# A change to a kernel

A Trainium2 kernel in Tile for eight cores. Each change is traced through the code before it is run; then its result is given, and at the end why.

## The inputs

From the reference program:

~~~python
kernel_name = 'mk_adj_resnorm_d2_adj_r2_9b1f3f'
~~~

The reference program's inputs, by name, type and shape, before any split over the cores:

~~~text
x: bfloat16 [8, 1024, 256]
adj: bfloat16 [1024, 1024]
L0_gnn_W: bfloat16 [256, 256]
L0_gnn_a: bfloat16 [512, 1]
L0_gnn_beta: bfloat16 [1]
L1_gnn_w3_w: bfloat16 [256, 512]
L1_gnn_w3_b: bfloat16 [256]
L1_gnn_u3_w: bfloat16 [256, 256]
L1_gnn_u3_b: bfloat16 [256]
L1_gnn_w4_w: bfloat16 [256, 512]
L1_gnn_w4_b: bfloat16 [256]
L1_gnn_w5_w: bfloat16 [256, 512]
L1_gnn_w5_b: bfloat16 [256]
L1_gnn_u5_w: bfloat16 [256, 256]
L1_gnn_u5_b: bfloat16 [256]
~~~

## The kernel

This version passes the check below.

~~~python
from contextlib import ExitStack
import concourse.bass as bass
import concourse.tile as tile
from concourse import mybir
from concourse.kernels.custom_comms.operand import get_peer_info
from concourse.libnrt import ArmIdentity
from concourse.masks import make_identity
F32 = mybir.dt.float32
BF = mybir.dt.bfloat16
HF = mybir.dt.float16
AF = mybir.ActivationFunctionType
OP = mybir.AluOpType
ET = mybir.EngineType
P = 128
N = 1024
D = 256
T = 8
H = 512
EPS = 1e-5
LAST_CHUNKS = [(0, 256), (256, 256), (512, 256), (768, 256)]
def input_shard_spec():
    return {"x": (("core_a", "core_b", "hbm"), None, None)}
def kernel(tc, ins, outs):
    nc = tc.nc
    x = ins["x"][0]
    adj = ins["adj"]
    out = outs[0]
    groups = [list(range(8))]
    with (
        tc.sbuf_pool(name="const", bufs=1) as cst,
        tc.sbuf_pool(name="state", bufs=1) as st,
        tc.sbuf_pool(name="work", bufs=2) as wk,
        tc.sbuf_pool(name="att", bufs=3) as at,
        tc.sbuf_pool(name="small", bufs=6) as sm,
        tc.psum_pool(name="psb", bufs=2) as psB,
        tc.psum_pool(name="psa", bufs=1) as psA,
        tc.manual_schedule(engines={ET.PE, ET.DVE, ET.Activation, ET.Pool, ET.SP}),
        ExitStack() as stack,
    ):
        x_nat = cst.tile([P, T, D], BF, name="x_nat")
        xr = x.rearrange("(t p) d -> p t d", p=P)
        w_nat = cst.tile([P, 2, D], BF, name="w_nat")
        arow = cst.tile([P, 512], BF, name="arow")
        nc.sync.dma_start(out=w_nat[:], in_=ins["L0_gnn_W"].rearrange("(k p) f -> p k f", p=P))
        nc.sync.dma_start(out=arow[:], in_=ins["L0_gnn_a"].rearrange("f o -> o f").broadcast_to([P, 512]))
        nc.sync.dma_start(out=x_nat[:, 0:4], in_=xr[:, 0:4])
        nc.sync.dma_start(out=x_nat[:, 4:8], in_=xr[:, 4:8])
        adj_nat = [cst.tile([P, N], BF, name=f"adj{t}") for t in range(T)]
        nc.sync.dma_start(out=adj_nat[0][:], in_=adj[0:P, :])
        beta = cst.tile([P, 1], BF, name="beta")
        nc.sync.dma_start(out=beta[:], in_=ins["L0_gnn_beta"].rearrange("(o f) -> o f", o=1).broadcast_to([P, 1]))
        pid = nc.sync.partition_id()
        adj_own = cst.tile([P, N], BF, name="adj_own")
        nc.sync.dma_start(out=adj_own[:], in_=adj[bass.ds(pid * P, P), :])
        wraw = {}
        for nm, w in (("L1_gnn_w4_w", 512), ("L1_gnn_u3_w", 256), ("L1_gnn_w5_w", 512), ("L1_gnn_u5_w", 256), ("L1_gnn_w3_w", 512)):
            wraw[nm] = cst.tile([P, 2, w], BF, name="raw_" + nm)
        def load_adj(*ts):
            for t in ts:
                nc.sync.dma_start(out=adj_nat[t][:], in_=adj[t * P:(t + 1) * P, :])
        def load_w(*nms):
            for nm in nms:
                nc.sync.dma_start(out=wraw[nm][:], in_=ins[nm].rearrange("(o p) i -> p o i", p=P))
        load_adj(1)
        load_w("L1_gnn_w4_w", "L1_gnn_u3_w")
        load_adj(2)
        load_w("L1_gnn_w5_w", "L1_gnn_u5_w", "L1_gnn_w3_w")
        load_adj(3, 4, 5)
        braw = cst.tile([P, 5, 2], BF, name="braw")
        for k, nm in enumerate(("L1_gnn_w3_b", "L1_gnn_u3_b", "L1_gnn_w4_b", "L1_gnn_w5_b", "L1_gnn_u5_b")):
            nc.sync.dma_start(out=braw[:, k, :], in_=ins[nm].rearrange("(o p) -> p o", p=P))
        load_adj(6, 7)
        ident = cst.tile([P, P], BF, name="ident")
        make_identity(nc, ident[:])
        warm = cst.tile([P, H], BF, name="warm")
        nc.vector.memset(warm[:], 0.0)
        nhalf = cst.tile([P, 4], F32, name="nhalf")
        nc.vector.memset(nhalf[:], -0.5)
        nident = cst.tile([P, P], BF, name="nident")
        nc.vector.tensor_scalar(nident[:], ident[:], -1.0, None, OP.mult)
        betaf = cst.tile([P, 1], F32, name="betaf")
        dgb = cst.tile([P, P], BF, name="dgb")
        bias_r = cst.tile([P, 2], F32, name="bias_r")
        bias_z = cst.tile([P, 2], F32, name="bias_z")
        bias_h = cst.tile([P, 2], F32, name="bias_h")
        adjT_own = cst.tile([P, T, P], BF, name="adjT_own")
        adjT = cst.tile([P, T, T, P], BF, name="adjT")
        wT = {k: cst.tile([P, 2, D], BF, name="wT_" + k) for k in ("w4", "u3", "d3", "w5", "u5")}
        xT = cst.tile([P, 2, N], BF, name="xT")
        hext = cst.tile([P, T, D], BF, name="hext")
        s1 = cst.tile([P, T], F32, name="s1")
        s1_02 = cst.tile([P, T], F32, name="s1_02")
        s2b08 = cst.tile([P, N], HF, name="s2b08")
        s2b02 = cst.tile([P, N], HF, name="s2b02")
        hN = [st.tile([P, T, D], BF, name=f"hN{s}") for s in range(3)]
        hT = [st.tile([P, 2, N], BF, name=f"hT{s}") for s in range(3)]
        every = [st.tile([P, 7, w // P, D], BF, name=f"every{i}") for i, (_, w) in enumerate(LAST_CHUNKS)]
        wp = psB.tile([P, H], F32, tag="hp", name="wp")
        for q in range(9):
            nc.tensor.matmul(wp[:], warm[:, 0:P], warm[:], start=True, stop=True)
        wa = cst.tile([P, 2, 2], F32, name="wa")
        wa1 = cst.tile([P, 2], BF, name="wa1")
        wa2b = cst.tile([P, 2, P], BF, name="wa2b")
        for a in (1, 0):
            for k in range(2):
                scr = wk.tile([P, D], F32, name="scr")
                nc.vector.tensor_tensor_reduce(scr[:], w_nat[:, k, :], arow[:, a * D:(a + 1) * D], 1.0, 0.0, OP.mult, OP.add, wa[:, k, a:a + 1])
                if a:
                    nc.vector.tensor_copy(wa2b[:, k, :], wa[:, k, 1:2].broadcast_to([P, P]))
        nc.vector.tensor_copy(wa1[:], wa[:, :, 0])
        for c in range(2):
            px = psB.tile([P, 2, H], BF, tag="tr", name="px")
            for k in range(2):
                for q in range(4):
                    nc.tensor.transpose(px[:, k, q * P:(q + 1) * P], x_nat[:, 4 * c + q, k * P:(k + 1) * P], ident[:])
            nc.vector.tensor_copy(xT[:, 0, c * H:(c + 1) * H], px[:, 0, :])
            nc.scalar.copy(xT[:, 1, c * H:(c + 1) * H], px[:, 1, :])
        ps1 = psA.tile([P, T], F32, tag="acc11", name="ps1")
        for c in range(2):
            cs = slice(c * H, (c + 1) * H)
            p2 = psB.tile([P, H], F32, tag="hp", name="p2")
            for k in range(2):
                nc.tensor.matmul(p2[:], wa2b[:, k, :], xT[:, k, cs], start=k == 0, stop=k == 1)
            nc.vector.tensor_scalar(s2b08[:, cs], p2[:], 0.8, None, OP.mult)
            nc.scalar.mul(s2b02[:, cs], p2[:], 0.2)
            for t in range(4 * c, 4 * c + 4):
                for k in range(2):
                    nc.tensor.matmul(ps1[:, t:t + 1], xT[:, k, t * P:(t + 1) * P], wa1[:, k:k + 1], start=k == 0, stop=k == 1)
        nc.vector.tensor_copy(s1[:], ps1[:])
        nc.vector.tensor_scalar(s1_02[:], ps1[:], 0.2, None, OP.mult)
        def x_times_w(i):
            ph = psA.tile([P, 2, D], F32, tag=f"acc{i % 2}{i // 2 % 2}", name="ph")
            for q in range(2):
                for k in range(2):
                    nc.tensor.matmul(ph[:, q, :], xT[:, k, (2 * i + q) * P:(2 * i + q + 1) * P], w_nat[:, k, :], start=k == 0, stop=k == 1)
            nc.scalar.copy(hext[:, 2 * i:2 * i + 2, :], ph[:])
        x_times_w(0)
        x_times_w(1)
        pt = psB.tile([P, T, P], BF, tag="tr", name="pt")
        for mt in range(T):
            nc.tensor.transpose(pt[:, mt, :], adj_own[:, mt * P:(mt + 1) * P], ident[:])
        nc.scalar.copy(adjT_own[:], pt[:])
        agc = ExitStack()
        cc = agc.enter_context(tc.collective(replica_groups=groups, shared_outs=[adjT[:]], sems=1))
        (ag_sem,) = cc.sems
        ag_inc = cc.remote_dma_broadcast_einops(adjT[:], adjT_own[:], remote_sem=ag_sem, repeat="R p t n -> S p R t n")
        ag_cc = cc
        x_times_w(2)
        spec = {
            "w4": [("L1_gnn_w4_w", 0, 1), ("L1_gnn_w4_w", 1, 1)],
            "u3": [("L1_gnn_u3_w", 0, 1)],
            "w5": [("L1_gnn_w5_w", 0, 1), ("L1_gnn_w5_w", 1, 1)],
            "u5": [("L1_gnn_u5_w", 0, 1)],
            "d3": [("L1_gnn_w3_w", 0, 1), ("L1_gnn_w3_w", 1, 1), ("L1_gnn_w4_w", 0, -1), ("L1_gnn_w4_w", 1, -1)],
        }
        def weights(key, slot):
            pw = psA.tile([P, 2, D], F32, tag=slot, name="pw")
            terms = spec[key]
            for ik in range(2):
                for o in range(2):
                    for q, (nm, half, sg) in enumerate(terms):
                        nc.tensor.matmul(pw[:, ik, o * P:(o + 1) * P], wraw[nm][:, o, half * D + ik * P:half * D + (ik + 1) * P],
                                         ident[:] if sg > 0 else nident[:], start=q == 0, stop=q == len(terms) - 1)
            nc.scalar.copy(wT[key][:], pw[:])
        es, nmxs, pes, dens, rdgs, peTs, hps, ags, rss, nbs, parts = ({} for _ in range(11))
        def leaky(t):
            es[t] = at.tile([P, N], HF, name="lk")
            nc.vector.tensor_scalar(es[t][:], s2b08[:], s1[:, t:t + 1], s1_02[:, t:t + 1], OP.add, OP.max)
        def leaky_add(t):
            nc.vector.tensor_tensor(es[t][:], es[t][:], s2b02[:], OP.add)
        def masked(t):
            e = at.tile([P, N], F32, name="e", bufs=2)
            mx = sm.tile([P, 1], F32, name="mx")
            nc.vector.tensor_tensor_reduce(e[:], es[t][:], adj_nat[t][:], 1.0, -3.0e38, OP.mult, OP.max, mx[:])
            nmx = sm.tile([P, 1], F32, name="nmx")
            nc.gpsimd.tensor_scalar(nmx[:], mx[:], -1.0, None, OP.mult)
            pe = at.tile([P, N], BF, name="pe")
            den = sm.tile([P, 1], F32, name="den")
            nc.scalar.activation(pe[:], e[:], AF.Exp, bias=nmx[:], accum_out=den[:])
            pes[t], dens[t] = pe, den
        def normaliser(t):
            dg = at.tile([P, P], BF, name="dg")
            rden = sm.tile([P, 1], F32, name="rden")
            nc.vector.reciprocal(rden[:], dens[t][:])
            if t >= 3:
                keep_hT(t - 3)
            nc.vector.tensor_scalar(dg[:], ident[:], rden[:], None, OP.mult)
            rdgs[t] = dg
        def turn(t, tail=False):
            peT = at.tile([P, T, P], BF, name="peT")
            for c in range(2):
                ptr = psB.tile([P, 4, P], F32, tag="tr", name="ptr")
                for j in range(4):
                    nc.tensor.matmul(ptr[:, j, :], pes[t][:, (4 * c + j) * P:(4 * c + j + 1) * P], rdgs[t][:], start=True, stop=True)
                if tail and c:
                    nc.vector.tensor_copy(peT[:, 4 * c:4 * c + 4, :], ptr[:])
                else:
                    nc.scalar.copy(peT[:, 4 * c:4 * c + 4, :], ptr[:])
            peTs[t] = peT
        def attend(t):
            hp = psB.tile([P, D], F32, tag="hp", name="hp")
            nc.tensor.matmul(hp[:], dgb[:], hext[:, t, :], start=True, stop=False)
            for j in range(T):
                nc.tensor.matmul(hp[:], peTs[t][:, j, :], hext[:, j, :], start=False, stop=j == T - 1)
            hps[t] = hp
        def elu_parts(t):
            m = at.tile([P, D], BF, name="m")
            nc.scalar.activation(m[:], hps[t][:], AF.Relu, scale=-1.0)
            ex = at.tile([P, D], BF, name="ex")
            nc.scalar.activation(ex[:], m[:], AF.Exp, scale=-1.0)
            parts[t] = (m, ex)
        def elu_sum(t, which):
            hp = hps[t]
            m, ex = parts[t]
            for q in which:
                nc.tensor.matmul(hp[:], ident[:], (x_nat[:, t, :], m[:], ex[:])[q], start=False, stop=q == 2, skip_group_check=True)
        def on_dve(t):
            return t % 2 == 1 or t >= 5
        def stats(t):
            ag = sm.tile([P, 1, 2], F32, name="ag")
            bn = sm.tile([P, 6], F32, name="bn")
            nc.vector.bn_stats(bn[:], hps[t][:])
            nc.vector.bn_aggr(ag[:, 0, :], bn[:])
            rs = rsqrt(nc, sm, ag, nhalf)
            rss[t], nbs[t] = rs, ag
        def norm_dve(t):
            nc.vector.tensor_scalar(hN[0][:, t, :], hps[t][:], nbs[t][:, 0, 0:1], rss[t][:, 0:1], OP.subtract, OP.mult)
        def norm(t):
            if on_dve(t):
                norm_dve(t)
            else:
                nb = sm.tile([P, 1], F32, name="nb")
                nc.gpsimd.tensor_scalar(nb[:], nbs[t][:, 0, 0:1], rss[t][:, 0:1], -1.0, OP.mult, OP.mult)
                nbs[t] = nb
                nc.scalar.activation(hN[0][:, t, :], hps[t][:], AF.Identity, bias=nbs[t][:], scale=rss[t][:, 0:1])
        pht = {}
        def turn_h(t):
            phT = psB.tile([P, 2, P], BF, tag="tr", name="phT")
            for k in range(2):
                nc.tensor.transpose(phT[:, k, :], hN[0][:, t, k * P:(k + 1) * P], ident[:])
            pht[t] = phT
        def keep_hT(t):
            nc.vector.tensor_copy(hT[0][:, :, t * P:(t + 1) * P], pht[t][:])
        acc = []
        def first_adj(t, cs=(0, 1)):
            if not acc:
                acc.extend(new_acc(psA))
            for c in cs:
                for k in range(2):
                    adj_mm(nc, acc, hN[0], adjT, t, k, c)
        leaky(0)
        for t in range(T):
            leaky_add(t)
            if t + 1 < T:
                leaky(t + 1)
            if t >= 2:
                elu_parts(t - 2)
            if t >= 1:
                normaliser(t - 1)
            if t >= 3:
                norm(t - 3)
            if t >= 1:
                turn(t - 1)
            if t >= 2:
                elu_sum(t - 2, (0, 1, 2))
            if t >= 5:
                first_adj(t - 5, (0,))
            masked(t)
            if t == 0:
                x_times_w(3)
                nc.gpsimd.tensor_copy(betaf[:], beta[:])
                nc.gpsimd.tensor_scalar(dgb[:], ident[:], betaf[:], None, OP.mult)
                weights("w4", "acc00")
            if t >= 2:
                stats(t - 2)
            if t == 1:
                weights("u3", "acc10")
                weights("w5", "acc01")
            if t == 2:
                weights("u5", "acc11")
            if t == 3:
                weights("d3", "acc00")
            if t == 4:
                nc.gpsimd.tensor_tensor(bias_z[:], braw[:, 0, :], braw[:, 1, :], OP.add)
                nc.gpsimd.tensor_tensor(bias_r[:], braw[:, 2, :], braw[:, 1, :], OP.add)
                nc.gpsimd.tensor_tensor(bias_h[:], braw[:, 3, :], braw[:, 4, :], OP.add)
                ag_cc.wait_inc(ag_sem, ag_inc, acquire=[adjT[:]])
                agc.close()
            if t >= 1:
                attend(t - 1)
            if t >= 3:
                turn_h(t - 3)
            if t >= 5:
                first_adj(t - 5, (1,))
        elu_parts(6)
        normaliser(7)
        turn(7, True)
        norm_dve(5)
        elu_sum(6, (0, 1, 2))
        turn_h(5)
        first_adj(3)
        attend(7)
        stats(6)
        keep_hT(5)
        first_adj(4, (0,))
        elu_parts(7)
        norm_dve(6)
        elu_sum(7, (0, 1))
        first_adj(4, (1,))
        elu_sum(7, (2,))
        stats(7)
        first_adj(5)
        turn_h(6)
        keep_hT(6)
        first_adj(6, (0,))
        norm_dve(7)
        turn_h(7)
        first_adj(6, (1,))
        first_adj(7)
        for ev in every:
            nc.gpsimd.memset(ev[:], 0.0)
        def new_aT():
            return [[wk.tile([P, H], BF, tag=f"aT{k}{c}", name=f"aT{k}{c}") for c in range(2)] for k in range(2)]
        aT = new_aT()
        evac(nc, aT, acc, 0)
        keep_hT(7)
        evac(nc, aT, acc, 1)
        fs = [slice(f * P, (f + 1) * P) for f in range(2)]
        class Chunk:
            def __init__(self, s, n0, w, a):
                self.s, self.n0, self.w, self.a = s, n0, w, a
                self.ns = slice(n0, n0 + w)
                self.last = s == 2
                if self.last:
                    self.hb = wk.tile([P, 2, w], BF, tag="hb", name="hb")
                    nc.gpsimd.tensor_tensor(self.hb[:], hT[2][:, :, self.ns], hT[0][:, :, self.ns], OP.add)
            def tiles(self, nm):
                w = self.w
                return [psB.tile([P, w], F32, tag=("tr", "hp")[f], name=f"{nm}{f}")[:] for f in range(2)]
            def mm(self, dst, key, src, start, stop, f):
                for k in range(2):
                    nc.tensor.matmul(dst[f], wT[key][:, k, fs[f]], src[k], start=start and k == 0, stop=stop and k == 1, skip_group_check=True)
            def u3(self):
                self.pr = self.tiles("pr")
                self.h = [hT[self.s][:, k, self.ns] for k in range(2)]
                for f in range(2):
                    self.mm(self.pr, "u3", self.h, True, False, f)
            def reset(self):
                w = self.w
                self.r, self.z, self.rh, self.hv, self.zh = (wk.tile([P, 2, w], BF, tag=nm, name=nm) for nm in ("r", "z", "rh", "hv", "zh"))
                for f in range(2):
                    self.mm(self.pr, "w4", self.a, False, True, f)
                    nc.scalar.activation(self.r[:, f, :], self.pr[f], AF.Sigmoid, bias=bias_r[:, f:f + 1])
                    nc.vector.tensor_tensor(self.rh[:, f, :], self.r[:, f, :], self.h[f], OP.mult)
                self.ph = self.tiles("ph")
                for f in range(2):
                    self.mm(self.ph, "w5", self.a, True, False, f)
            def update(self):
                for f in range(2):
                    self.mm(self.pr, "d3", self.a, False, True, f)
                    nc.scalar.activation(self.z[:, f, :], self.pr[f], AF.Sigmoid, bias=bias_z[:, f:f + 1])
                hfull = hT[self.s][:, :, self.ns]
                base = self.hb[:] if self.last else hfull
                nc.vector.tensor_tensor(self.zh[:], self.z[:], hfull, OP.mult)
                nc.vector.tensor_tensor(self.zh[:], base, self.zh[:], OP.subtract)
            def new_h(self):
                if self.last:
                    self.hn = wk.tile([P, 2, self.w], BF, tag="hn", name="hn")[:]
                else:
                    self.hn = hT[self.s + 1][:, :, self.ns]
                for f in range(2):
                    self.mm(self.ph, "u5", [self.rh[:, k, :] for k in range(2)], False, True, f)
                    nc.scalar.activation(self.hv[:, f, :], self.ph[f], AF.Tanh, bias=bias_h[:, f:f + 1])
                    nc.vector.tensor_tensor(self.hv[:, f, :], self.z[:, f, :], self.hv[:, f, :], OP.mult)
                    nc.vector.tensor_tensor(self.hn[:, f, :], self.hv[:, f, :], self.zh[:, f, :], OP.add)
            def back(self, pool, tag):
                nt = self.w // P
                self.pn = pool.tile([P, nt, D], BF, tag=tag, name="pn")
                for k in range(2):
                    for q in range(nt):
                        nc.tensor.transpose(self.pn[:, q, k * P:(k + 1) * P], self.hn[:, k, q * P:(q + 1) * P], ident[:])
                if not self.last:
                    nc.vector.tensor_copy(hN[self.s + 1][:, self.n0 // P:self.n0 // P + nt, :], self.pn[:])
            def finish(self, i):
                nt = self.w // P
                og = wk.tile([P, nt, D], BF, tag="og", name="og")
                ag = sm.tile([P, nt, 2], F32, tag="agl", name="agl")
                rs = rstd(nc, sm, [self.pn[:, q, :] for q in range(nt)], ag, nhalf)
                self.fin = (i, og, ag, rs)
            def send(self):
                i, og, ag, rs = self.fin
                for q in range(self.w // P):
                    nc.vector.tensor_scalar(og[:, q, :], self.pn[:, q, :], ag[:, q, 0:1], rs[:, q:q + 1], OP.subtract, OP.mult)
                gather(tc, nc, cc, i, og, every[i])
                rows = out[:, self.ns, :].rearrange("b (t p) d -> p b t d", p=P)
                nc.sync.dma_start(out=rows[:, 0], in_=og[:])
                for q in range(self.w // P):
                    nc.sync.dma_start(out=rows[:, 1:8, q], in_=every[i][:, :, q])
        for s in range(2):
            c0, c1 = (Chunk(s, c * H, H, [aT[k][c][:] for k in range(2)]) for c in range(2))
            c0.u3()
            c0.reset()
            c0.update()
            c0.new_h()
            c1.u3()
            c1.reset()
            c0.back(psA, "acc10")
            c1.update()
            c1.new_h()
            if s == 0:
                acc = new_acc(psA)
                for t in range(3):
                    for k in range(2):
                        for c in range(2):
                            adj_mm(nc, acc, hN[1], adjT, t, k, c)
                c1.back(psB, "tr")
                for k in range(2):
                    for c in range(2):
                        adj_mm(nc, acc, hN[1], adjT, 3, k, c)
                aT = new_aT()
                for c in range(2):
                    for t in range(4, 8):
                        for k in range(2):
                            adj_mm(nc, acc, hN[1], adjT, t, k, c)
                    evac(nc, aT, acc, c)
        cc = stack.enter_context(tc.collective(replica_groups=groups, shared_outs=[e[:] for e in every], sems=len(LAST_CHUNKS)))
        slots = ["acc00", "acc10", "acc01", "acc11"]
        la, aa, ch = {}, {}, {}
        def last_adj(j, ts):
            n0, w = LAST_CHUNKS[j]
            if j not in la:
                la[j] = psA.tile([P, 2, w], F32, tag=slots[j % 4], name="la")
            for k in range(2):
                for t in ts:
                    nc.tensor.matmul(la[j][:, k, :], hN[2][:, t, k * P:(k + 1) * P], adjT[:, n0 // P:(n0 + w) // P, t, :],
                                     start=t == 0 and k == 0, stop=t == T - 1, skip_group_check=True)
            if T - 1 in ts:
                a = wk.tile([P, 2, w], BF, tag="la", name="lasb")
                nc.scalar.copy(a[:, 0, :], la[j][:, 0, :])
                nc.vector.tensor_copy(a[:, 1, :], la[j][:, 1, :])
                ch[j] = Chunk(2, n0, w, [a[:, k, :] for k in range(2)])
        lo, hi = range(4), range(4, 8)
        last_adj(0, lo)
        last_adj(1, lo)
        c1.back(psB, "tr")
        last_adj(2, lo)
        last_adj(3, lo)
        last_adj(0, hi)
        last_adj(1, hi)
        ch[0].u3()
        ch[0].reset()
        ch[0].update()
        last_adj(2, hi)
        ch[0].new_h()
        ch[1].u3()
        ch[1].reset()
        ch[1].update()
        ch[0].back(psA, slots[0])
        ch[0].finish(0)
        last_adj(3, hi)
        ch[0].send()
        ch[1].new_h()
        ch[2].u3()
        ch[2].reset()
        ch[2].update()
        ch[1].back(psA, slots[1])
        ch[1].finish(1)
        ch[3].u3()
        ch[2].new_h()
        ch[1].send()
        ch[3].reset()
        ch[3].update()
        ch[2].back(psA, slots[2])
        ch[2].finish(2)
        ch[3].new_h()
        ch[2].send()
        ch[3].back(psA, slots[3])
        ch[3].finish(3)
        ch[3].send()
def new_acc(psA):
    return [[psA.tile([P, H], F32, tag=f"acc{k}{c}", name=f"acc{k}{c}") for c in range(2)] for k in range(2)]
def gather(tc, nc, cc, ci, og, ev):
    arms = [ArmIdentity(k, n=128) for k in range(128)]
    at = {a.logical: a for a in arms}
    def route(a):
        return get_peer_info(a.pa, at[a.logical - a.logical % 8].pa)
    for arm in tc.SwitchCoreId([ET.Pool], n=128):
        rank = arm.logical % 8
        if rank:
            to = route(arm)
            cc.remote_dma(ev[:, rank - 1], og[:], remote_sem=cc.sems[ci], pid=to.peer_pid, routing_id=to.peer_routing_id, dma_engine_mask=to.peer_dma_mask)
        else:
            total = sum(bin(route(at[arm.logical + r]).peer_dma_mask).count("1") for r in range(1, 8))
            cc.wait_entry_barrier(synchronizes=[ev[:]])
            cc.wait_inc(cc.sems[ci], total, acquire=[ev[:]])
def adj_mm(nc, acc, hn, adjT, t, k, c):
    nc.tensor.matmul(acc[k][c][:], hn[:, t, k * P:(k + 1) * P], adjT[:, 4 * c:4 * c + 4, t, :], start=t == 0, stop=t == T - 1)
def evac(nc, aT, acc, c):
    nc.scalar.copy(aT[0][c][:], acc[0][c][:])
    nc.vector.tensor_copy(aT[1][c][:], acc[1][c][:])
def rstd(nc, sm, srcs, ag, nhalf):
    n = len(srcs)
    bn = sm.tile([P, n, 6], F32, tag=f"bn{n}", name="bn")
    for q, src in enumerate(srcs):
        nc.vector.bn_stats(bn[:, q, :], src)
        nc.vector.bn_aggr(ag[:, q, :], bn[:, q, :])
    return rsqrt(nc, sm, ag, nhalf)
def rsqrt(nc, sm, ag, nhalf):
    n = ag.shape[1]
    ve = sm.tile([P, n], F32, tag=f"ve{n}", name="ve")
    nc.gpsimd.tensor_scalar(ve[:], ag[:, :, 1], EPS, None, OP.add)
    rs = sm.tile([P, n], F32, tag=f"rs{n}", name="rs")
    nc.gpsimd.tensor_tensor(rs[:], ve[:], nhalf[:, 0:n], OP.pow)
    return rs
~~~

## The check

Each version is built for the chip and then run in the instruction-level simulator with its race detector on. The run must end, and the outputs must be finite and agree with the reference within bounds. A version can fail by a data race, a semaphore race, a deadlock, NaN or inf, wrong values, a read of memory that it has not written, or a refusal by the build. The simulator fills memory that was never written with NaN and refuses most reads of bytes that still belong to an earlier tile. Tile gives a tile its slot at its first write; tiles of one tag take their slots in the order in which the code first writes them, while other ready work may be reordered; a deadlock over slots is found when the kernel is built.

## Change 1, to the kernel above

~~~diff
--- before.py
+++ after.py
@@ -79,6 +79,7 @@
         nident = cst.tile([P, P], BF, name="nident")
         nc.vector.tensor_scalar(nident[:], ident[:], -1.0, None, OP.mult)
         betaf = cst.tile([P, 1], F32, name="betaf")
+        sig = cst.tile([P, 1], F32, name="sig")
         dgb = cst.tile([P, P], BF, name="dgb")
         bias_r = cst.tile([P, 2], F32, name="bias_r")
         bias_z = cst.tile([P, 2], F32, name="bias_z")
@@ -263,8 +264,8 @@
                 turn(t - 1)
             if t >= 2:
                 elu_sum(t - 2, (0, 1, 2))
-            if t >= 5:
-                first_adj(t - 5, (0,))
+            if t >= 4:
+                first_adj(t - 4, (0,))
             masked(t)
             if t == 0:
                 x_times_w(3)
@@ -290,44 +291,11 @@
                 attend(t - 1)
             if t >= 3:
                 turn_h(t - 3)
-            if t >= 5:
-                first_adj(t - 5, (1,))
-        elu_parts(6)
-        normaliser(7)
-        turn(7, True)
-        norm_dve(5)
-        elu_sum(6, (0, 1, 2))
-        turn_h(5)
-        first_adj(3)
-        attend(7)
-        stats(6)
-        keep_hT(5)
-        first_adj(4, (0,))
-        elu_parts(7)
-        norm_dve(6)
-        elu_sum(7, (0, 1))
-        first_adj(4, (1,))
-        elu_sum(7, (2,))
-        stats(7)
-        first_adj(5)
-        turn_h(6)
-        keep_hT(6)
-        first_adj(6, (0,))
-        norm_dve(7)
-        turn_h(7)
-        first_adj(6, (1,))
-        first_adj(7)
-        for ev in every:
-            nc.gpsimd.memset(ev[:], 0.0)
-        def new_aT():
-            return [[wk.tile([P, H], BF, tag=f"aT{k}{c}", name=f"aT{k}{c}") for c in range(2)] for k in range(2)]
-        aT = new_aT()
-        evac(nc, aT, acc, 0)
-        keep_hT(7)
-        evac(nc, aT, acc, 1)
+            if t >= 4:
+                first_adj(t - 4, (1,))
         fs = [slice(f * P, (f + 1) * P) for f in range(2)]
         class Chunk:
-            def __init__(self, s, n0, w, a):
+            def __init__(self, s, n0, w, a=None):
                 self.s, self.n0, self.w, self.a = s, n0, w, a
                 self.ns = slice(n0, n0 + w)
                 self.last = s == 2
@@ -396,9 +364,45 @@
                 nc.sync.dma_start(out=rows[:, 0], in_=og[:])
                 for q in range(self.w // P):
                     nc.sync.dma_start(out=rows[:, 1:8, q], in_=every[i][:, :, q])
+        elu_parts(6)
+        normaliser(7)
+        norm_dve(5)
+        turn(7, True)
+        elu_sum(6, (0, 1, 2))
+        turn_h(5)
+        first_adj(4, (0,))
+        attend(7)
+        stats(6)
+        keep_hT(5)
+        elu_parts(7)
+        nc.scalar.activation(sig[:], nhalf[:, 0:1], AF.Sigmoid)
+        norm_dve(6)
+        first_adj(4, (1,))
+        first_adj(5)
+        elu_sum(7, (0, 1, 2))
+        turn_h(6)
+        stats(7)
+        keep_hT(6)
+        first_adj(6)
+        c0 = Chunk(0, 0, H)
+        c0.u3()
+        norm_dve(7)
+        turn_h(7)
+        first_adj(7)
+        for ev in every:
+            nc.gpsimd.memset(ev[:], 0.0)
+        def new_aT():
+            return [[wk.tile([P, H], BF, tag=f"aT{k}{c}", name=f"aT{k}{c}") for c in range(2)] for k in range(2)]
+        aT = new_aT()
+        evac(nc, aT, acc, 0)
+        keep_hT(7)
+        evac(nc, aT, acc, 1)
         for s in range(2):
-            c0, c1 = (Chunk(s, c * H, H, [aT[k][c][:] for k in range(2)]) for c in range(2))
-            c0.u3()
+            if s:
+                c0 = Chunk(s, 0, H)
+                c0.u3()
+            c1 = Chunk(s, H, H)
+            c0.a, c1.a = ([aT[k][c][:] for k in range(2)] for c in range(2))
             c0.reset()
             c0.update()
             c0.new_h()
~~~

### Trace

1. The diff, hunk by hunk.
 - `sig`: a new `[P, 1]` F32 tile in `cst`, 4 bytes per partition.
 - Loop, before `masked(t)`: `first_adj(t - 5, (0,))` from t=5 becomes `first_adj(t - 4, (0,))` from t=4. Touches banks `acc00`, `acc10`, tiles `hN[0]` and `adjT`.
 - Loop end: the c=1 half moves the same way; banks `acc01`, `acc11`.
 - The tail after the loop and `new_aT`/`evac` move below the class; `Chunk` gets `a=None`.
 - New tail: reordered calls, a Sigmoid into `sig`, and `c0 = Chunk(0, 0, H)` with `c0.u3()` before `norm_dve(7)`; tags `tr` and `hp`.
 - The s loop builds `c0` only for s=1, builds `c1` itself, and sets `.a` afterwards.

2. `sig`. The write is `nc.scalar.activation(sig[:], nhalf[:, 0:1], AF.Sigmoid)`. The input was filled by `nc.vector.memset(nhalf[:], -0.5)`, is SBUF F32, and the function is one already used in `reset`. Nobody reads `sig`. The Trainium skill's ScalarE page says a switch of table set costs a load, so this only moves that cost. Closed.

3. First trips of `first_adj`, on the `hN[0]` operand. `norm(t - 3)` runs for t>=3, ahead of `first_adj` in the iteration.
 - t=4: reads tile 0, normalised at t=3.
 - t=5: reads tile 1, normalised at t=4.
 - t=6: tile 2, normalised at t=5.
 - t=7: tile 3, normalised at t=6; `norm(4)` runs at t=7.
 Each slice is written one iteration earlier. That operand closes.

4. Accumulation. `start=t == 0, stop=t == T - 1` in `adj_mm`. Each `acc` tile is `[P, H]` F32 = 2048 bytes, one bank, so no other group's start clears its bits. Tiles 0 to 3 come in the loop, tiles 4, 5, 6, 7 in the tail, each for c=0 and c=1 once:
 - tile 4: `first_adj(4, (0,))`, then `first_adj(4, (1,))`;
 - 5, 6 and 7 whole.
 Count is 8 per bank, with tile 0 first and 7 last. Closed.

5. Slots of the `acc` tags, one buffer each. Is `acc00` free at t=4? Its last earlier user is `weights("d3", "acc00")` at t=3, evacuated by `nc.scalar.copy(wT[key][:], pw[:])`. `acc10` and `acc01` end with `u3` and `w5` at t=1, and `acc11` with `u5` at t=2. The tensors are traced before the new tiles, so the slot waits are satisfiable. Closed.

6. The `adjT` operand of the same matmuls. Who writes it, and what orders the read? The bytes come from `cc.remote_dma_broadcast_einops(adjT[:], adjT_own[:], remote_sem=ag_sem, ...)`: every core writes its own R slice into every other core's `adjT`. The arrival is made known locally only by
 `ag_cc.wait_inc(ag_sem, ag_inc, acquire=[adjT[:]])`,
 inside `if t == 4`.
 Iteration t=4 in written order: `leaky_add(4)`, `leaky(5)`, `elu_parts(2)`, `normaliser(3)`, `norm(1)`, `turn(3)`, `elu_sum(2, ...)`, `first_adj(0, (0,))`, `masked(4)`, `stats(2)`, then the `bias` adds, then the wait. So `first_adj(0, (0,))` comes before the wait.
 It executes, for k=0 and 1, c=0, a matmul with moving operand `adjT[:, 0:4, 0, :]`, the slices of ranks 0 to 3. On any core at least three of those four are written by other cores.

7. Can something else order that read after the remote writes? The PE queue is in `tc.manual_schedule(engines={ET.PE, ...})`, so the matmul stays in front of later PE work. The matmul's other dependencies are `hN[0]` tile 0 (local ACT), and the `acc` slots (local ACT copies). The local completion of this core's own broadcast, even if tracked as a write to `adjT`, says nothing of the seven other senders. No other line waits on `ag_sem`. In the earlier version the first reader was `first_adj(0, (0,))` at t=5, after the wait at t=4. This does not close: two matmuls read `adjT` with nothing ordering them after the incoming writes. The c=1 half, `first_adj(0, (1,))` at the end of t=4, comes after the wait and is ordered.

8. Which form does it take? The broadcast is issued before the attention loop, and the PE reaches these matmuls after four iterations of work, each with [P, 1024] Vector passes and Exp. The senders move 128 x 1024 bf16 each, 256 KiB per destination. By then the bytes have probably landed, so the values would be right but the read is unordered with remote DMA writes: a data race. If a sender is late, the read hits unwritten memory instead. The race stands on every schedule; the unwritten read only on some.

9. Tail, psB tags with two slots each. `tr`: `ptr` x2 of `turn(7)`, phT5, phT6, pr0, phT7, then ph0. phT6 is released by `keep_hT(6)` before phT7 is needed; phT5 by `keep_hT(5)` before pr0. ph0 needs the slot of phT7, released by `keep_hT(7)`, traced before `c0.reset()`. `hp`: hp6, hp7, pr1, ph1. pr1 takes hp6's slot, released at `norm_dve(6)`, traced before `c0.u3()`; ph1 takes hp7's after `norm_dve(7)`. No cycle.

10. Early `c0.u3()` reads `hT[0][:, k, 0:512]`, tiles 0 to 3. `keep_hT(t - 3)` in `normaliser(3)` to `normaliser(7)` covers 0 to 4. Written. `fs` and `wT["u3"]` exist by then. Closed.

11. The s loop. For s=0, `c0` exists with `pr` open; `c0.a, c1.a` are set from `aT` before `c0.reset()`, the first use of `a`. For s=1, `c0 = Chunk(1, 0, H)` follows the new `aT`. `norm_dve(5)` before `turn(7, True)` exchanges independent work: it reads hp5 and `stats(5)`, run at t=7. Closed.

12. Weighing: the tail reorder, the slots and the accumulation close. The unclosed place is the c=0 half of `first_adj(0)` at t=4, which reads `adjT` before `wait_inc(... acquire=[adjT[:]])`. It is unordered with writes by other cores on every schedule; an unwritten read is the possible alternative. The forecast is a data race on `adjT`.

Verdict before the run: it fails with a data race (chance of passing: 4 in 100).

### Result

The version failed with a data race.

~~~text
concourse.bass_interp.WorkerRaceCondition: Worker process crashed during simulation: 1 (exit code 1), 2 (exit code 1), 3 (exit code 1), 4 (exit code 1), 5 (exit code 1), 6 (exit code 1), 7 (exit code 1), 8 (exit code 1)
Worker 1 raised bass_rust.RaceCondition: Multi-core race on adjT_180: prior op issued by core 0, current op issued by core 0 (detected on core 0)
READ(adjT_180) without proper synchronization with prior op WRITE(adjT_180) that updates collective_0_88 to 2, but this READ only waited on collective_0_88 >= 0.
Prior Instruction I-302 :  PL RemoteDMABroadcastHostgenTriggerAnt wait:S[monotonic_255]>=R[Pool_monotonic_255_cnt] out=[dt.bfloat16@adjT_180_set:[[8192, 128], [1, 8192]]] in=[dt.bfloat16@adjT_own_179_set:[[1024, 128], [1, 1024]]] contiguous_bytes=2048 remote_sem=101 remote_sem_name=collective_0_88 local_sem_update=SyncUpdate(sync_type='semaphore', id=119, ant_name='DMAHOSTGEN1_88', update_mode='sem-add-imm', update_value=16, update_reg=None) src_stride_d=0 src_stride_i=262144 src_stride_j=0 dst_stride_s=2048 dst_stride_i=262144 dst_stride_j=0 dim_i=128 dim_j=1 dst_shared=False cce=0 cce_dtype= [cut]
Current Instruction I-563 :  PE Matmult wait:S[DMAHOSTGEN0_88]>=16 out=[dt.float32@acc00_559_set:[[512, 128], [1, 512]]] in=[dt.bfloat16@adjT_180_set:[[8192, 128], [1024, 4], [1, 128]], dt.bfloat16@hN0_192_set:[[2048, 128], [1, 128]]] start_tensor_calc=True stop_tensor_calc=False tile_size=(128, 128) tile_position=(0, 0) ldweights=False  layer=timed_kernel
Prior Instruction Traceback:
File "kernel.py", line 147, in kernel
ag_inc = cc.remote_dma_broadcast_einops(adjT[:], adjT_own[:], remote_sem=ag_sem, repeat="R p t n -> S p R t n")
~~~

## Trying a fix

Steps 6 and 7 hold: PE `Matmult` I-563, writing `acc00_559_set`, reads `adjT_180` having waited only on `collective_0_88` >= 0, whereas broadcast I-302 raises it to 2. The instruction dump is cut. The acquire must precede `first_adj(0, (0,))`, so it belongs in `t == 3`.

~~~diff
--- before.py
+++ after.py
@@ -282,10 +282,10 @@
             if t == 3:
                 weights("d3", "acc00")
+                ag_cc.wait_inc(ag_sem, ag_inc, acquire=[adjT[:]])
+                agc.close()
             if t == 4:
                 nc.gpsimd.tensor_tensor(bias_z[:], braw[:, 0, :], braw[:, 1, :], OP.add)
                 nc.gpsimd.tensor_tensor(bias_r[:], braw[:, 2, :], braw[:, 1, :], OP.add)
                 nc.gpsimd.tensor_tensor(bias_h[:], braw[:, 3, :], braw[:, 4, :], OP.add)
-                ag_cc.wait_inc(ag_sem, ag_inc, acquire=[adjT[:]])
-                agc.close()
             if t >= 1:
                 attend(t - 1)
~~~

Both halves of `first_adj(0)` now follow the acquire, so each read of `adjT` waits for the full count. Every send is issued before the attention loop and needs nothing from the waiting PE, so no cycle arises. The earlier `agc.close()` is the new risk; a second fault in the reordered tail is the other. The slots of `tr`, `hp` and the `acc` tags recount cleanly, so a pass is likely. Chance of passing: 90 in 100.

The patched version passed the check.

The run confirms that with the two lines at t=3 each read of `adjT` waits for its arrivals; the patched version was not run on a chip. The patch cures the fault and keeps all of change 1, with no printed overlap given up. The forecast's "Every send is issued before the attention loop" fits the broadcast alone: `gather` issues its `cc.remote_dma` sends after it. Its "so it belongs in `t == 3`" is stricter than the rule: the two lines need only be traced before `first_adj(0, (0,))`, which a place above that call within t=4 would also satisfy; that placement was not run.

## Why change 1 failed

A settled fact about the tool decides the case: `wait_inc` executes nothing by default, and of this core's accesses to the `acquire=` buffers only those traced after it wait for the count. Before the change the first read came at t=5, after the declaration at t=4. A chip could be harmed too: the matmul reads slices that peers write, with no wait for their arrival. Whether they arrive late was not run.

The trace in hindsight. Steps 6 and 7 decided it, and they hold. The reported pair has core 0 on both sides: its own broadcast's write against its own read. The peers' writes, which step 7 stresses, lack the same wait.

Step 8's "probably landed" was a guess about timing; the result leaves it open. The run reported the race and not the unwritten read, and the patched version showed neither.

To carry over. When a read of a buffer filled by remote writes is moved earlier, check that its first traced read still follows the `wait_inc` that lists that buffer in `acquire=`, including order within one loop iteration.
